# A change to a kernel

A Trainium2 kernel in raw Bass. Each change is traced through the code before it is run; then its result is given, and at the end why.

## The inputs

From the reference program:

~~~python
kernel_name = 'mk_flamingo_gated_d2_seqx_r8_cdb7c4'
~~~

The reference program's inputs, by name, type and shape:

~~~text
x: float32 [64, 128, 128]
ctx_1024: float32 [64, 120, 128]
mask_BxS2_if1: int32 [64, 120]
g_xattn: float32 [2]
g_ffn: float32 [2]
L0_xattn_ln_gamma: float32 [128]
L0_xattn_ln_beta: float32 [128]
L0_xattn_W_in: float32 [128, 1024]
L0_xattn_W_out: float32 [1024, 128]
L0_xattn_b_out: float32 [128]
L0_ffn_Wg_s: float32 [256, 128]
L0_ffn_Wu_s: float32 [256, 128]
L0_ffn_Wd_s: float32 [128, 256]
L0_ffn_Wg: float32 [8, 256, 128]
L0_ffn_Wu: float32 [8, 256, 128]
L0_ffn_Wd: float32 [8, 128, 256]
L0_ffn_Wr: float32 [8, 128]
L0_ffn_rb: float32 [8]
L1_xattn_Wq: float32 [128, 1024]
L1_xattn_bq: float32 [1024]
L1_xattn_Wk: float32 [128, 1024]
L1_xattn_bk: float32 [1024]
L1_xattn_Wv: float32 [128, 1024]
L1_xattn_bv: float32 [1024]
L1_xattn_Wo: float32 [1024, 128]
L1_xattn_bo: float32 [128]
L1_ffn_gate_w: float32 [8, 128]
L1_ffn_correction_bias: float32 [8]
L1_ffn_Wg: float32 [8, 128, 64]
L1_ffn_Wu: float32 [8, 128, 64]
L1_ffn_Wd: float32 [8, 64, 128]
L1_ffn_Wg_s: float32 [128, 64]
L1_ffn_Wu_s: float32 [128, 64]
L1_ffn_Wd_s: float32 [64, 128]
~~~

## The kernel

This version passes the check below. Parts that the changes do not touch are left out, as marked.

~~~python
from contextlib import ExitStack
import concourse.bass as bass
from concourse import mybir
F32 = mybir.dt.float32
I32 = mybir.dt.int32
ALU = mybir.AluOpType
ACT = mybir.ActivationFunctionType
AX_X = mybir.AxisListType.X
B, S, D = 64, 128, 128
SC = 120
H, DH = 16, 64
HD = H * DH
MT = HD // 128
NB = 4
G = B // NB
T = NB * S
TC = NB * SC
E = 8
I0 = 256
U0 = E + 1
U1 = E // 2 + 1
LN_EPS = 1e-5
COS_EPS = 1e-8
HALF_LOG_COS_EPS = -9.210340371976182
NORM2_MIN = 1e-19
MASKED = -1e30
ROUTE_SCALE = 2.5
HB = 4
BLK = NB * H // HB
A_BANKS, D_BANKS = 4, 3
RING = 4
A_JOBS = {"L0A": 2 + MT, "KT": 2 * NB, "L1": 2 + 2 * MT + BLK + 2 * NB, "R1": 1, "F0": 1 + 2 * U0,
          "F0K": 1 + 2 * U0 + 2 * NB, "F1": U1}
D_JOBS = {"L0A": 2 * NB, "Q": 1, "L0B": BLK + 2 * NB, "L1": 2 * NB + BLK, "R1": 1, "F0": 2 * U0 + U0,
          "F0K": 2 * U0 + U0, "F1": U1 + 2 * (U1 - 1) + 1}
M_JOBS = {"L0A": 1, "L0B": 1, "L1": 1, "F0": 1, "F0K": 1}
LN1 = {"stat": NB, "aggr": NB, "rstd": 2}
RAISED = {
# ... lines 39 to 53 left out
FIRST = [("N", 0), ("L0A", 0), ("KT", 0), ("Q", 0), ("L0B", 0), ("N", 1), ("L0A", 1), ("F0K", 0), ("Q", 1)]
LOOP = [("L0B", 1), ("N", 2), ("L1", 0), ("L0A", 2), ("R1", 0), ("F0K", 1), ("Q", 2), ("F1", 0)]
LAST = [("L0B", 1), ("L1", 0), ("R1", 0), ("F0", 1), ("F1", 0), ("L1", 1), ("R1", 1), ("F1", 1)]
TRIPS = G - 2
def raised(stages, sem):
    return sum(RAISED[s].get(sem, 0) for s, _ in stages)
class At:
    def __init__(self, section, index, t):
        self.section, self.index, self.t = section, index, t
    def stage(self):
        return self.section[self.index][0]
    def before(self):
        return At(self.section, self.index - 1, self.t)
    def latest(self, stage):
        return At(self.section, max(n for n in range(self.index) if self.section[n][0] == stage), self.t)
    def bank(self, done, banks, k):
        return (raised(self.section[:self.index], done) + k) % banks
    def freed(self, done, banks, k):
        return max(k - banks + 1, -raised(self.section[:self.index], done))
    def __call__(self, sem, k=0):
        if self.section is FIRST:
            return raised(FIRST[: self.index], sem) + k
        if self.section is LOOP:
            each = raised(LOOP, sem)
            n = raised(FIRST, sem) + raised(LOOP[: self.index], sem) + k
            return self.t * each + n if each else n
        return raised(FIRST, sem) + TRIPS * raised(LOOP, sem) + raised(LAST[: self.index], sem) + k
def run_stages(eng, programs):
    for n, (stage, d) in enumerate(FIRST):
        programs.get(stage, nothing)(d, At(FIRST, n, 0))
    with eng.Fori(0, TRIPS) as t:
        for n, (stage, d) in enumerate(LOOP):
            programs.get(stage, nothing)(t + d, At(LOOP, n, t))
    for n, (stage, d) in enumerate(LAST):
        programs.get(stage, nothing)(TRIPS + d, At(LAST, n, 0))
def nothing(g, at):
    pass
def s_job(n):
    return n + sum(1 for k in range(2 * NB) if 2 * k + 3 < n)
def av_job(k):
    return min(2 * k + 4, BLK) + k
def g0_job(with_kt, u, half=0):
    return 1 + 2 * u + half + (min(u, 2 * NB) if with_kt else 0)
def kt_job(j):
    return 3 * j + 3
T_LAG, AV_LAG = 4, 6
def t_job(n):
    return 2 + 2 * MT + n + sum(1 for k in range(2 * NB) if 2 * k + 1 + AV_LAG - 1 < n + T_LAG)
def ot_job(k):
    return 2 + 2 * MT + min(2 * k + AV_LAG - T_LAG + 1, BLK) + k
def u0_job(u, half):
    return half if u == 0 else 2 + 3 * (u - 1) + half
def y0_job(u):
    return 3 * u + 4 if u < U0 - 1 else 3 * u + 2
def u1_job(u):
    return (0, 1)[u] if u < 2 else 3 * u - 3
def y1_job(u, part=0):
    if u == 0:
        return 2
    return (3 * u + 1 if u < U1 - 1 else 3 * u) + part
def flamingo_kernel(nc, x, ctx_in, mask, g_xattn, g_ffn, ln_gamma, ln_beta, w_in, w_out, b_out,
                    w0g, w0u, w0d, w0r, r0b, wq, bq, wk, bk, wv, bv, wo, bo,
                    w1r, c1b, w1g, w1u, w1d, w1gs, w1us, w1ds, out, scratch):
    with ExitStack() as ctx:
        def sb(name, shape, dt=F32):
            return ctx.enter_context(nc.sbuf_tensor(name, shape, dt))
        def sem(name):
            return ctx.enter_context(nc.semaphore(name))
        win_sb = sb("win_sb", [128, HD])
        wout_sb = sb("wout_sb", [128, MT, D])
        wq_sb = sb("wq_sb", [128, HD])
        wk_sb = sb("wk_sb", [128, HD])
        wv_sb = sb("wv_sb", [128, HD])
        wo_sb = sb("wo_sb", [128, MT, D])
# ... lines 128 to 149 left out
        before = sb("before", [128, E, E])
# ... lines 151 to 157 left out
        maskb = sb("maskb", [128, NB, SC])
        x1 = sb("x1", [128, NB, D])
        x2 = sb("x2", [128, NB, D])
# ... lines 161 to 166 left out
        xn = {k: sb(f"xn_{k}", [128, NB, D]) for k in ("L0A", "F0", "L1", "F1")}
# ... lines 168 to 170 left out
        cT = sb("cT", [128, NB, SC])
        qT = sb("qT", [128, MT, T])
        kz = sb("kz", [128, NB, MT, 2, SC])
        v_sb = sb("v_sb", [SC, NB, HD])
# ... lines 175 to 184 left out
        er = sb("er", [128, RING, HB * S])
# ... lines 186 to 190 left out
        rmx = sb("rmx", [128, RING, HB])
        nmx = sb("nmx", [128, RING, HB])
# ... lines 193 to 214 left out
        PA = ctx.enter_context(nc.psum_tensor("PA", [128, A_BANKS, 512], F32))
        PD = ctx.enter_context(nc.psum_tensor("PD", [128, D_BANKS, 512], F32))
        PM = ctx.enter_context(nc.psum_tensor("PM", [128, 512], F32))
# ... lines 218 to 227 left out
        a_full, a_done = sem("a_full"), sem("a_done")
        d_full, d_done = sem("d_full"), sem("d_done")
        m_full, m_done = sem("m_full"), sem("m_done")
# ... lines 231 to 233 left out
        xn0_ready, xn1_ready, xn2_ready, xn3_ready = sem("xn0_ready"), sem("xn1_ready"), sem("xn2_ready"), sem("xn3_ready")
# ... lines 235 to 241 left out
        mask_ready = sem("mask_ready")
        rmax, exp_ready, rsum, pnorm = sem("rmax"), sem("exp_ready"), sem("rsum"), sem("pnorm")
# ... lines 244 to 250 left out
        SMALL = [(gamma_sb[:], ln_gamma.rearrange("(p a) -> p a", a=1)), (beta_sb[:], ln_beta.rearrange("(p a) -> p a", a=1)),
# ... lines 252 to 258 left out
        N_SMALL = 16 * len(SMALL)
# ... lines 260 to 265 left out
            def s_n(g, at):
                if at.index:
                    sp.wait_ge(res, at("res"))
                sp.dma_start(x_in[:], x_g[g]).then_inc(x_loaded, 16)
                sp.dma_start(c_in[:], c_g[g]).then_inc(c_loaded, 16)
            def load_logs(g, n):
                sp.dma_start(er[0:SC, n % RING, :].rearrange("p (h q) -> p h q", h=HB),
                             scratch[g, n * HB:(n + 1) * HB, :].unsqueeze(0)
                             .broadcast_to([SC, HB, S])).then_inc(zq_loaded[n % RING], 16)
# ... lines 275 to 291 left out
            def s_q(g, at):
                sp.wait_ge(d_done, at("d_done", 1))
                sp.dma_start(scratch[g], qrowT[:]).then_inc(scr_written, 16)
                sp.wait_ge(scr_written, at("scr", 16))
                for n in range(RING):
                    load_logs(g, n)
            def s_l0b(g, at):
                for k in range(2 * NB):
                    if k >= 2:
                        sp.wait_ge(d_done, at("d_done", av_job(k - 2) + 1))
                    rows = scratch[g, NB * H + k * 8:NB * H + k * 8 + 8, :].rearrange("(m r) q -> r m q", r=2)
                    for p in range(2):
                        sp.dma_start(ab[64 * p:64 * p + 64, k % 2, :, :],
                                     rows[p].unsqueeze(0).broadcast_to([64, NB, S])).then_inc(ab_loaded[k % 2], 16)
                    for n in (2 * k + RING, 2 * k + RING + 1):
                        if n < BLK:
                            sp.wait_ge(d_done, at("d_done", s_job(n - RING) + 1))
                            load_logs(g, n)
            def s_f0(g, at):
                if at.section is not FIRST:
                    sp.wait_ge(mask_ready, at("mask"))
                    sp.wait_ge(a_done, at("a_done"))
                sp.dma_start(c_raw[:], c_g[g]).then_inc(craw_loaded, 16)
                sp.dma_start(mask_in[:], mask_g[g].rearrange("(a n) -> a n", a=1).broadcast_to([128, TC])).then_inc(mask_loaded, 16)
            def s_f1(g, at):
                sp.wait_ge(d_done, at("d_done", D_JOBS["F1"]))
                sp.dma_start(out_g[g], y_out[:]).then_inc(out_written, 16)
# ... lines 319 to 321 left out
        N_CONST = 16
# ... lines 323 to 343 left out
            def rstd_of(at, k, n, src, dst, parts=128):
                pool.tensor_tensor(rst[0:parts, dst, :], src, eps4[0:parts, :], ALU.add).then_inc(rstd, 1)
                pool.wait_ge(rstd, at("rstd", k + 1))
                pool.tensor_tensor(rst[0:parts, dst, :], rst[0:parts, dst, :], minus_half[0:parts, :], ALU.pow).then_inc(rstd, 1)
# ... lines 348 to 360 left out
            def p_ln(at, slot):
                pool.wait_ge(aggr, at("aggr", NB))
                rstd_of(at, 0, 2, mv[:, (slot - 3) * NB:(slot - 2) * NB, 1], slot)
            def p_l0a(g, at):
                for m in range(MT):
                    pool.wait_ge(a_done, at("a_done", 2 + m + 1))
                    if m >= 2:
                        pool.wait_ge(qsq_used, at("qsq_used", m - 1))
                    pool.tensor_tensor(qsq[:, m % 2, :], qT[:, m, :], qT[:, m, :], ALU.mult).then_inc(qsq_ready, 1)
            def scale_values(at, job_of):
                pool.wait_ge(nrm, at("nrm"))
                for b in range(NB):
                    pool.wait_ge(a_full, at("a_full", job_of(2 * b + 1) + 1))
                    val = v_sb[:, b, :].rearrange("p (h d) -> p h d", h=H)
                    pool.tensor_tensor(val, val, rkh[:, b * H:(b + 1) * H].unsqueeze(2).broadcast_to([SC, H, DH]),
                                       ALU.mult).then_inc(vs_ready, 1)
            def p_kt(g, at):
                scale_values(at, lambda j: j)
            def p_l0b(g, at):
                pool.wait_ge(nrm, at("nrm"))
                for n in range(BLK):
                    pool.wait_ge(zq_loaded[n % RING], at("zq_in", 16 * (n // RING + 1)))
                    blk = er[0:SC, n % RING, :].rearrange("p (h q) -> p h q", h=HB)
                    pool.tensor_tensor(blk, blk, zk[:, n * HB:(n + 1) * HB].unsqueeze(2).broadcast_to([SC, HB, S]),
                                       ALU.add).then_inc(zadd, 1)
                p_ln(at, 5)
            def p_l1(g, at):
                for n in range(BLK):
                    blk = er[:, n % RING, 0:HB * SC].rearrange("p (h k) -> p h k", h=HB)
                    pool.wait_ge(rsum, at("rsum", n + 1))
                    pool.tensor_tensor(blk, blk, rrc[:, n % RING, :].unsqueeze(2).broadcast_to([128, HB, SC]),
                                       ALU.mult).then_inc(pnorm, 1)
                p_ln(at, 6)
            def p_f0(g, at):
                if at.stage() == "F0K":
                    scale_values(at, kt_job)
                p_ln(at, 7)
# ... lines 398 to 402 left out
            def bank(at, k):
                act.wait_ge(a_full, at("a_full", k + 1))
                return PA[:, at.bank("a_done", A_BANKS, k), :]
# ... lines 406 to 410 left out
                def square(b):
                    act.wait_ge(d_done, at("d_done", 2 * b + 2))
                    if b >= 1:
                        act.wait_ge(kn2_ready, at("kn2", b))
                    nc.scalar.activation(vsq[:], v_sb[:, b, :], ACT.Square).then_inc(vsq_ready, 1)
# ... lines 416 to 420 left out
            def keys(at, job, j):
                b, t0 = j // 2, 4 * (j % 2)
                src = bank(at, job)[:, 0:4 * SC].rearrange("p (t k) -> p t k", t=4)
                nc.scalar.activation(kz[0:64, b, t0:t0 + 4, 0, :], src[0:64], ACT.Copy)
                nc.scalar.activation(kz[64:128, b, t0:t0 + 4, 1, :], src[64:128], ACT.Copy).then_inc(a_done, 1)
            def a_kt(g, at):
                log_norms(at.latest("L0A"))
                for j in range(2 * NB):
                    keys(at, j, j)
            def log_norms(at):
                act.wait_ge(nrm, at("nrm", 2))
                nc.scalar.activation(lg2[:], n2[:], ACT.Ln).then_inc(logs, 1)
                act.wait_ge(logs, at("logs", 1))
                nc.scalar.activation(rn0[:], lg2[:], ACT.Exp, scale=-0.5).then_inc(logs, 1)
            def a_l0b(g, at):
                for n in range(BLK):
                    act.wait_ge(zadd, at("zadd", n + 1))
                    nc.scalar.activation(er[0:SC, n % RING, :], er[0:SC, n % RING, :], ACT.Tanh).then_inc(tanh_ready, 1)
# ... lines 439 to 483 left out
            def a_r1(g, at):
                nc.scalar.activation(xT3[:], bank(at, 0), ACT.Copy).then_inc(a_done, 1)
            def a_f1(g, at):
                if at.before().stage() == "R1":
                    act.wait_ge(d_done, at.before()("d_done", 1))
                    nc.scalar.activation(gth1[:], lgt1[:], ACT.Tanh, scale=0.5).then_inc(gate1_ready, 1)
                for j in range(U1):
                    if j >= 2:
                        act.wait_ge(d_done, at("d_done", u1_job(j - 2) + 1))
                    parts = 64 if j == 0 else 128
                    nc.scalar.activation(sg[0:parts, j % 2, :], bank(at, j)[0:parts, :], ACT.Silu).then_inc(a_done, 1)
            run_stages(act, {"L0A": a_l0a, "KT": a_kt, "F0K": a_f0, "L0B": a_l0b, "L1": a_l1, "R1": a_r1, "F0": a_f0, "F1": a_f1})
        @block.vector
        def _(dve):
# ... lines 498 to 503 left out
            def scale_ffn0():
                dve.wait_ge(w_ffn0, 48)
                nc.vector.tensor_scalar(w0d_sb[:], w0d_sb[:], gates[:, 2:3], None, ALU.mult).then_inc(scaled, 1)
            def scale_rest():
                dve.wait_ge(w_attn1, 64)
                nc.vector.tensor_scalar(wo_sb[:], wo_sb[:], gates[:, 1:2], None, ALU.mult).then_inc(scaled, 1)
                for m in range(MT):
                    nc.vector.tensor_copy(oT[:].rearrange("p a b q -> p (a b) q")[:, m, :],
                                          bv_sb[:, m:m + 1].broadcast_to([128, 128])).then_inc(bvb, 1)
                dve.wait_ge(w_ffn1, 16 * 7)
                nc.vector.tensor_scalar(w1d_sb[:], w1d_sb[:], gates[:, 3:4], None, ALU.mult).then_inc(scaled, 1)
                dve.wait_ge(bias1_full, 1)
                nc.vector.tensor_tensor(bias1_sb[:], PM[:, 0:D], bias1_sb[:], ALU.add).then_inc(scaled, 1)
            def bank(at, k):
                dve.wait_ge(d_full, at("d_full", k + 1))
                return PD[:, at.bank("d_done", D_BANKS, k), :]
            def row_stats(at, k, src, slot, parts):
                for b in range(NB):
                    nc.vector.bn_stats(stats[0:parts, slot + b, :], src[:, b, :]).then_inc(stat, 1)
                dve.wait_ge(stat, at("stat", k + NB))
                nc.vector.tensor_copy(held[0:parts, :], stats[0:parts, slot, 0:1])
                for b in range(NB):
                    nc.vector.bn_aggr(mv[0:parts, slot + b, :], stats[0:parts, slot + b, :]).then_inc(aggr, 1)
            def normalise(src, dst, slot, r, parts, ready):
                for b in range(NB):
                    nc.vector.tensor_scalar(dst[:, b, :], src[:, b, :], mv[0:parts, slot + b, 0:1],
                                            rst[0:parts, r, b:b + 1], ALU.subtract, ALU.mult).then_inc(ready, 1)
# ... lines 531 to 543 left out
            def v_l0a(g, at):
                def key_norms(b):
                    dve.wait_ge(vsq_ready, at("vsq", b + 1))
                    nc.vector.tensor_reduce(nw[0:SC, 1, b * H:(b + 1) * H],
                                            vsq[:].rearrange("p (h d) -> p h d", h=H), AX_X, ALU.add).then_inc(kn2_ready, 1)
# ... lines 549 to 569 left out
                dve.wait_ge(nrm, at("nrm", 5))
                nc.vector.scalar_tensor_tensor(qrow[:, 1, :], nw2[:, 0, :], 1.5, rn0[:, 0, :], ALU.add, ALU.mult).then_inc(nrm, 1)
                nc.vector.scalar_tensor_tensor(rkh[:], nw2[0:SC, 1, :], 1.5, rn0[0:SC, 1, :], ALU.add, ALU.mult).then_inc(nrm, 1)
                nc.vector.tensor_scalar(zk[:], lg2[0:SC, 1, :], 0.25, -HALF_LOG_COS_EPS, ALU.mult, ALU.add).then_inc(nrm, 1)
            def residual(at, src, bias, dst):
                dve.wait_ge(m_full, at("m_full", 1))
                nc.vector.tensor_tensor(dst[:], PM[:].rearrange("p (b d) -> p b d", b=NB), src[:], ALU.add).then_inc(m_done, 1)
                dve.wait_ge(m_done, at("m_done", 1))
                nc.vector.tensor_tensor(dst[:], dst[:], bias[:].unsqueeze(1).broadcast_to([128, NB, D]), ALU.add).then_inc(res, 1)
                dve.wait_ge(res, at("res", 1))
            def finish_norm(at, src, dst, r, ready):
                dve.wait_ge(rstd, at("rstd", 2))
                normalise(src, dst, (r - 3) * NB, r, 128, ready)
            def v_l0b(g, at):
                dve.wait_ge(scaled, 3)
                for s in range(BLK + 4):
                    if s < BLK:
                        dve.wait_ge(tanh_ready, at("tanh", s + 1))
                        nc.vector.scalar_tensor_tensor(pT[:, s % RING, :, :].rearrange("p h q -> p (h q)"),
                                                       er[0:SC, s % RING, :], 1.0, bank(at, s_job(s))[0:SC, :],
                                                       ALU.add, ALU.mult).then_inc(d_done, 1)
                    if s >= 3 and s % 2 == 1 and (s - 3) // 2 < 2 * NB:
                        k = (s - 3) // 2
                        dve.wait_ge(ab_loaded[k % 2], at("ab_in", 32 * (k // 2 + 1)))
                        nc.vector.tensor_tensor(oT[:, k % 2, :, :], bank(at, av_job(k)).rearrange("p (m q) -> p m q", m=NB),
                                                ab[:, k % 2, :, :], ALU.mult).then_inc(d_done, 1)
                residual(at, x_in, bias0_sb, x1)
                row_stats(at, 0, x1, 2 * NB, 128)
                if at.section is LAST:
                    finish_norm(at, x1, xn["F0"], 5, xn1_ready)
            def v_l1(g, at):
                for j in range(2 * NB):
                    b, half = j // 2, j % 2
                    nc.vector.tensor_copy(v_sb[:, b, half * 512:half * 512 + 512], bank(at, j)[0:SC, :]).then_inc(d_done, 1)
                dve.wait_ge(mask_loaded, at("mask_in"))
                nc.vector.tensor_scalar(maskb[:].rearrange("p b k -> p (b k)"), mask_in[:], 0.0, MASKED,
                                        ALU.is_equal, ALU.mult).then_inc(mask_ready, 1)
                dve.wait_ge(mask_ready, at("mask", 1))
                nc.vector.tensor_tensor(maskb[:], maskb[:], causal[:].unsqueeze(1).broadcast_to([128, NB, SC]),
                                        ALU.add).then_inc(mask_ready, 1)
                dve.wait_ge(mask_ready, at("mask", 2))
                for s in range(BLK + 2):
                    if s < BLK:
                        n, b = s, s * HB // H
                        blk = er[:, n % RING, 0:HB * SC].rearrange("p (h k) -> p h k", h=HB)
                        if n >= RING:
                            dve.wait_ge(a_full, at("a_full", t_job(n - RING) + 1))
                        nc.vector.tensor_tensor(blk, bank(at, 2 * NB + n)[:, 0:HB * SC].rearrange("p (h k) -> p h k", h=HB),
                                                maskb[:, b, :].unsqueeze(1).broadcast_to([128, HB, SC]),
                                                ALU.add).then_inc(d_done, 1)
                        dve.wait_ge(d_done, at("d_done", 2 * NB + n + 1))
                        nc.vector.tensor_reduce(rmx[:, n % RING, :], blk, AX_X, ALU.max).then_inc(rmax, 1)
                        dve.wait_ge(rmax, at("rmax", 2 * n + 1))
                        nc.vector.tensor_scalar(nmx[:, n % RING, :], rmx[:, n % RING, :], -DH ** -0.5, None, ALU.mult).then_inc(rmax, 1)
                    if s >= 2:
                        n = s - 2
                        dve.wait_ge(exp_ready, at("exp", n + 1))
                        nc.vector.reciprocal(rrc[:, n % RING, :], rsm[:, n % RING, :]).then_inc(rsum, 1)
                residual(at, x2, bias1_sb, x3)
                row_stats(at, 0, x3, 3 * NB, 128)
                if at.section is LAST:
                    finish_norm(at, x3, xn["F1"], 6, xn3_ready)
            def ranks(done, name, at, k, scores, tri, n, beats, ties):
                mine = scores[:, :, 0:n].unsqueeze(3).broadcast_to([128, NB, n, n])
                other = scores[:, :, 0:n].unsqueeze(2).broadcast_to([128, NB, n, n])
                tri_b = tri[:].unsqueeze(1).broadcast_to([128, NB, n, n])
                nc.vector.tensor_tensor(beats, other, mine, ALU.is_gt).then_inc(done, 1)
                nc.vector.tensor_tensor(ties, other, mine, ALU.is_ge).then_inc(done, 1)
                dve.wait_ge(done, at(name, k + 2))
                nc.vector.tensor_tensor(ties, ties, tri_b, ALU.mult).then_inc(done, 1)
                dve.wait_ge(done, at(name, k + 3))
                nc.vector.tensor_tensor(beats, beats, ties, ALU.max).then_inc(done, 1)
                dve.wait_ge(done, at(name, k + 4))
                nc.vector.tensor_reduce(rank[:, :, 0:n], beats, AX_X, ALU.add).then_inc(done, 1)
                dve.wait_ge(done, at(name, k + 5))
            pairs = biased[:].rearrange("p b (n r) -> p b n r", r=2)
            def flat(tile):
                return tile[:].rearrange("p b e -> p (b e)")
            def router0(at):
                dve.wait_ge(gate_ready, at("gate", 1))
                nc.vector.tensor_scalar(prob[:], gth[:], 0.5, 0.5, ALU.mult, ALU.add).then_inc(route, 1)
                dve.wait_ge(route, at("route", 1))
                ranks(route, "route", at, 1, prob, before, E, cmp_a[:], cmp_b[:])
                nc.vector.scalar_tensor_tensor(flat(cw0), flat(rank), 2.0, flat(prob), ALU.is_lt, ALU.mult).then_inc(route, 1)
                dve.wait_ge(route, at("route", 7))
            def router1(at):
                dve.wait_ge(gate1_ready, at("gate1", 1))
                nc.vector.tensor_scalar(prob1[:], gth1[:], 0.5, 0.5, ALU.mult, ALU.add).then_inc(route1, 1)
                dve.wait_ge(route1, at("route1", 1))
                nc.vector.tensor_tensor(biased[:], prob1[:], c1b_sb[:].unsqueeze(1).broadcast_to([128, NB, E]),
                                        ALU.add).then_inc(route1, 1)
                dve.wait_ge(route1, at("route1", 2))
                nc.vector.tensor_tensor(gsum[:], pairs[:, :, :, 0], pairs[:, :, :, 1], ALU.add).then_inc(route1, 1)
                dve.wait_ge(route1, at("route1", 3))
            def router1_groups(at):
                ranks(route1, "route1", at, 3, gsum, before4, E // 2, cmp_a[:, :, 0:E // 2, 0:E // 2], cmp_b[:, :, 0:E // 2, 0:E // 2])
                nc.vector.tensor_scalar(gsel[:], rank[:, :, 0:E // 2], 2.0, None, ALU.is_lt).then_inc(route1, 1)
                dve.wait_ge(route1, at("route1", 9))
                nc.vector.tensor_tensor(choice[:].rearrange("p b (n r) -> p b n r", r=2), pairs,
                                        gsel[:].unsqueeze(3).broadcast_to([128, NB, E // 2, 2]), ALU.mult).then_inc(route1, 1)
                dve.wait_ge(route1, at("route1", 10))
# ... lines 671 to 683 left out
            def v_f0(g, at):
                dve.wait_ge(m_full, at("m_full", 1))
                nc.vector.tensor_tensor(lgt[:], PM[:, 0:NB * E].rearrange("p (b e) -> p b e", b=NB),
                                        r0b_sb[:].unsqueeze(1).broadcast_to([128, NB, E]), ALU.add).then_inc(m_done, 1)
                for u in range(U0 + 1):
                    if u < U0:
                        for half in range(2):
                            dve.wait_ge(a_done, at("a_done", g0_job(at.stage() == "F0K", u, half) + 1))
                            nc.vector.tensor_tensor(hid[:, u % 2, half, :], bank(at, u0_job(u, half)), sg[:, half, :],
                                                    ALU.mult).then_inc(d_done, 1)
# ... lines 694 to 697 left out
                    if u >= 1:
                        y = bank(at, y0_job(u - 1)).rearrange("p (b d) -> p b d", b=NB)
                        if u == 1:
                            nc.vector.tensor_tensor(x2[:], y, x1[:], ALU.add).then_inc(d_done, 1)
                        else:
                            e = u - 2
                            dve.wait_ge(d_done, at("d_done", y0_job(e) + 1))
                            for b in range(NB):
                                add = nc.vector.scalar_tensor_tensor(x2[:, b, :], y[:, b, :], cw0[:, b, e:e + 1],
                                                                     x2[:, b, :], ALU.mult, ALU.add)
                            add.then_inc(d_done, 1)
                dve.wait_ge(d_done, at("d_done", D_JOBS["F0"]))
                row_stats(at, 0, x2, 4 * NB, 128)
                if at.section is LAST:
                    finish_norm(at, x2, xn["L1"], 7, xn2_ready)
            def v_q(g, at):
                nc.vector.tensor_copy(qrowT[:], bank(at, 0)[:, 0:128]).then_inc(d_done, 1)
                if at.before().stage() == "F0K":
                    finish_norm(at.before(), x2, xn["L1"], 7, xn2_ready)
                if at.section is FIRST and at.before().stage() == "F0K":
                    scale_rest()
            def v_r1(g, at):
                nc.vector.tensor_copy(lgt1[:], bank(at, 0)[:, 0:NB * E].rearrange("p (b e) -> p b e", b=NB)).then_inc(d_done, 1)
            def v_f1(g, at):
                for u in range(U1 + 1):
                    if u < U1:
                        parts = 64 if u == 0 else 128
                        dve.wait_ge(a_done, at("a_done", 1 + u))
                        nc.vector.tensor_tensor(hid[0:parts, u % 2, 0, :], bank(at, u1_job(u))[0:parts, :],
                                                sg[0:parts, u % 2, :], ALU.mult).then_inc(d_done, 1)
                    if u == 1:
                        if at.before().stage() == "R1":
                            router1(at.before())
                            router1_groups(at.before())
                            router1_experts(at.before())
                        y = bank(at, y1_job(0)).rearrange("p (b d) -> p b d", b=NB)
                        store_taken(g, at)
                        nc.vector.tensor_tensor(y_out[:], y, x3[:], ALU.add).then_inc(d_done, 1)
                    if u >= 2:
                        for part in range(2):
                            dve.wait_ge(d_done, at("d_done", y1_job(u - 2, part if u > 2 else 0) + 1))
                            y = bank(at, y1_job(u - 1, part)).rearrange("p (b e d) -> p b e d", b=2, e=2)
                            for r in range(2):
                                e = 2 * (u - 2) + r
                                for b in range(2):
# ... lines 743 to 745 left out
                                    last = r == 1 and b == 1
                                    step.then_inc(d_done if last else added, 1)
                                if r == 0:
                                    dve.wait_ge(added, at("added", 3 * (2 * (u - 2) + part) + 2))
            def store_taken(g, at):
                dve.wait_ge(out_written, at("out"))
            run_stages(dve, {"N": v_n, "L0A": v_l0a, "Q": v_q, "L0B": v_l0b, "L1": v_l1, "R1": v_r1, "F0": v_f0, "F0K": v_f0, "F1": v_f1})
        @block.tensor
        def _(pe):
            def a_bank(at, k, needs=-10 ** 6):
                done = at("a_done", max(at.freed("a_done", A_BANKS, k), needs))
                if at.section is not FIRST or done > 0:
                    pe.wait_ge(a_done, done)
                return PA[:, at.bank("a_done", A_BANKS, k), :]
            def d_bank(at, k, needs=-10 ** 6):
                done = at("d_done", max(at.freed("d_done", D_BANKS, k), needs))
                if at.section is not FIRST or done > 0:
                    pe.wait_ge(d_done, done)
                return PD[:, at.bank("d_done", D_BANKS, k), :]
            def m_bank(at):
                if not (at.section is FIRST and at.index == 1):
                    pe.wait_ge(m_done, at("m_done"))
                return PM
            def turn_tiles(at, k, src, parts, width):
                dst = a_bank(at, k)
                for b in range(NB):
                    last = pe.transpose(dst[:, b * width:b * width + width], src[:, b, :], ident[0:parts, 0:parts])
                last.then_inc(a_full, 1)
            def head_norms(at, m):
                if m == 0:
                    m_bank(at)
                pe.wait_ge(qsq_ready, at("qsq", m + 1))
                for b in range(NB):
                    last = pe.matmul(PM[:, b * H + 2 * m:b * H + 2 * m + 2], qsq[:, m % 2, b * S:(b + 1) * S], halves[:],
                                     start=True, stop=True)
                last.then_inc(m_full if m == MT - 1 else qsq_used, 1)
            def last_head_norms(at):
                head_norms(at, MT - 2)
                head_norms(at, MT - 1)
            def values(at, k, weights):
                b, half = k // 2, k % 2
                pe.matmul(d_bank(at, k)[0:SC, :], cT[:, b, :], weights[:, half * 512:half * 512 + 512],
                          start=True, stop=True).then_inc(d_full, 1)
            def t_l0a(g, at):
                if at.section is FIRST and at.index == 1:
                    pe.wait_ge(const, N_CONST)
                    pe.wait_ge(w_attn0, 32)
                pe.wait_ge(xn0_ready, at("xn0", -NB))
                turn_tiles(at, 0, xn["L0A"], 128, S)
                pe.wait_ge(xn0_ready, at("xn0"))
                turn_tiles(at, 1, c_in, SC, SC)
                for m in range(MT):
                    pe.matmul(a_bank(at, 2 + m, 1), win_sb[:, m * 128:(m + 1) * 128], xT[:], start=True, stop=True).then_inc(a_full, 1)
                    pe.wait_ge(a_done, at("a_done", 2))
                    values(at, m, win_sb)
                    if m >= 2:
                        head_norms(at, m - 2)
            def turn_keys(at, job, j):
                b, t0 = j // 2, 4 * (j % 2)
                dst = a_bank(at, job)
                for i in range(4):
                    last = pe.transpose(dst[:, i * SC:(i + 1) * SC], v_sb[:, b, (t0 + i) * 128:(t0 + i + 1) * 128],
                                        ident[0:SC, 0:SC])
                last.then_inc(a_full, 1)
            def t_kt(g, at):
                pe.wait_ge(d_done, at("d_done"))
                for j in range(2 * NB):
                    turn_keys(at, j, j)
                    if j == 1:
                        last_head_norms(at.latest("L0A"))
            def t_q(g, at):
                pe.wait_ge(nrm, at("nrm", -2))
                pe.transpose(d_bank(at, 0)[:, 0:128], qrow[:].rearrange("p a b -> p (a b)"), ident[:]).then_inc(d_full, 1)
                if at.section is FIRST and at.before().stage() == "F0K":
                    pe.wait_ge(scaled, 5)
# ... lines 821 to 828 left out
            def attention_out(dst, k):
                b = k // 2
                for i in range(8):
                    h = 8 * (k % 2) + i
                    last = pe.matmul(dst[64 * (i % 2):64 * (i % 2) + 64, (i // 2) * S:(i // 2 + 1) * S],
                                     v_sb[:, b, h * DH:(h + 1) * DH], pT[:, (2 * k + i // 4) % RING, i % 4, :],
                                     start=True, stop=True)
                return last
            def project_out(k, weights):
                b, half = k // 2, k % 2
                for i in range(4):
                    last = pe.matmul(PM[:, b * D:(b + 1) * D], oT[:, k % 2, i, :], weights[:, 4 * half + i, :],
                                     start=(half == 0 and i == 0), stop=(half == 1 and i == 3))
                return last
            def t_l0b(g, at):
                pe.wait_ge(scaled, 3)
                for s in range(BLK + 6):
                    if s < BLK:
                        b = s * HB // H
                        if s == 0:
                            pe.wait_ge(a_done, at("a_done"))
                        dst = d_bank(at, s_job(s))
                        for i in range(HB):
                            h = (s * HB + i) % H
                            last = pe.matmul(dst[0:SC, i * S:(i + 1) * S], kz[:, b, h // 2, h % 2, :],
                                             qT[:, h // 2, b * S:(b + 1) * S], start=True, stop=True)
                        last.then_inc(d_full, 1)
                    if s >= 5 and s % 2 == 1 and (s - 5) // 2 < 2 * NB:
                        k = (s - 5) // 2
                        if k == 0:
                            m_bank(at)
                        pe.wait_ge(d_done, at("d_done", av_job(k) + 1))
                        last = project_out(k, wout_sb)
                        if k == 2 * NB - 1:
                            last.then_inc(m_full, 1)
                    if s >= 3 and s % 2 == 1 and (s - 3) // 2 < 2 * NB:
                        k = (s - 3) // 2
                        pe.wait_ge(vs_ready, at("vs", 0))
                        dst = d_bank(at, av_job(k), s_job(2 * k + 1) + 1)
                        attention_out(dst, k).then_inc(d_full, 1)
            def t_l1(g, at):
                pe.wait_ge(craw_loaded, at("craw_in"))
                pe.wait_ge(xn2_ready, at("xn2"))
                turn_tiles(at, 0, xn["L1"], 128, S)
                turn_tiles(at, 1, c_raw, SC, SC)
                for m in range(MT):
                    pe.matmul(a_bank(at, 2 + 2 * m, 2), wq_sb[:, m * 128:(m + 1) * 128], xT[:], start=True,
                              stop=True).then_inc(a_full, 1)
                    pe.matmul(a_bank(at, 3 + 2 * m)[:, 0:TC], wk_sb[:, m * 128:(m + 1) * 128],
                              cT[:].rearrange("p b k -> p (b k)"), start=True, stop=True).then_inc(a_full, 1)
                    values(at, m, wv_sb)
                for s in range(BLK + AV_LAG + 2):
                    if s < BLK:
                        b = s * HB // H
                        if s == 0:
                            pe.wait_ge(a_done, at("a_done", 2 + 2 * MT))
                        dst = d_bank(at, 2 * NB + s)
                        for i in range(2):
                            t = (s * HB + 2 * i) % H // 2
                            last = pe.matmul(dst[:, i * 2 * SC:(i + 1) * 2 * SC], qT[:, t, b * S:(b + 1) * S],
                                             kz[:, b, t, :, :].rearrange("p r k -> p (r k)"), start=True, stop=True)
                        last.then_inc(d_full, 1)
                    if T_LAG <= s < BLK + T_LAG:
                        n = s - T_LAG
                        dst = a_bank(at, t_job(n))
                        pe.wait_ge(pnorm, at("pnorm", n + 1))
                        for i in range(HB):
                            last = pe.transpose(dst[0:SC, i * S:(i + 1) * S], er[:, n % RING, i * SC:(i + 1) * SC], ident[:])
                        last.then_inc(a_full, 1)
                    if s >= AV_LAG + 2 and s % 2 == 0 and (s - AV_LAG - 2) // 2 < 2 * NB:
                        k = (s - AV_LAG - 2) // 2
                        if k == 0:
                            m_bank(at)
                        pe.wait_ge(a_done, at("a_done", ot_job(k) + 1))
                        last = project_out(k, wo_sb)
                        if k == 2 * NB - 1:
                            last.then_inc(m_full, 1)
                    if s >= AV_LAG and s % 2 == 0 and (s - AV_LAG) // 2 < 2 * NB:
                        k = (s - AV_LAG) // 2
                        dst = a_bank(at, ot_job(k), t_job(2 * k + 1) + 1)
                        attention_out(dst, k).then_inc(a_full, 1)
            def router(dst, xT_of, weights):
                for b in range(NB):
                    last = pe.matmul(dst[:, b * E:(b + 1) * E], xT_of[:, b * S:(b + 1) * S], weights[:], start=True, stop=True)
                return last
            def t_f0(g, at):
                if at.section is FIRST:
                    pe.wait_ge(scaled, 4)
# ... lines 917 to 921 left out
                m_bank(at)
                pe.wait_ge(a_done, at("a_done", 1))
                router(PM, xTf, w0r_sb).then_inc(m_full, 1)
                for u in range(U0 + 1):
                    if u < U0:
                        w = U0 - 1 if u == 0 else u - 1
                        for half in range(2):
                            cols = slice(half * 128, half * 128 + 128)
                            pe.matmul(a_bank(at, g0_job(with_kt, u, half)), w0g_sb[:, w, cols], xTf[:], start=True, stop=True).then_inc(a_full, 1)
                            pe.matmul(d_bank(at, u0_job(u, half)), w0u_sb[:, w, cols], xTf[:], start=True, stop=True).then_inc(d_full, 1)
                    if with_kt and u < 2 * NB:
                        turn_keys(at, kt_job(u), u)
                    if u >= 1:
                        w = U0 - 1 if u == 1 else u - 2
                        dst = d_bank(at, y0_job(u - 1), u0_job(u - 1, 1) + 1)
                        for b in range(NB):
                            for half in range(2):
                                last = pe.matmul(dst[:, b * D:(b + 1) * D], hid[:, (u - 1) % 2, half, b * S:(b + 1) * S],
                                                 w0d_sb[:, w, half, :], start=(half == 0), stop=(half == 1))
                        last.then_inc(d_full, 1)
            def t_r1(g, at):
                pe.wait_ge(xn3_ready, at("xn3"))
                turn_tiles(at, 0, xn["F1"], 128, S)
                if at.before().stage() == "L0A":
                    last_head_norms(at.before())
                dst = d_bank(at, 0)
                pe.wait_ge(a_done, at("a_done", 1))
                router(dst, xT3, w1r_sb).then_inc(d_full, 1)
# ... lines 950 to 970 left out
def kernel(**inputs):
# ... lines 972 to 976 left out
    def rows(a):
        return a.reshape(MT, 128, -1).transpose(1, 0, 2)
    def pairs(a):
        return a.transpose(1, 0, 2).reshape(D, E // 2, 128)
    def up0(routed, shared):
        return _np.concatenate([routed, shared[None]]).transpose(2, 0, 1)
# ... lines 983 to 1000 left out
    args = {k: nc.dram_tensor(k, a.shape, _mybir.dt.from_np(a.dtype), kind="ExternalInput").ap() for k, a in arrays.items()}
    out = nc.dram_tensor("out", (B, S, D), F32, kind="ExternalOutput").ap()
    scratch = nc.dram_tensor("scratch", (G, 128, 128), F32, kind="Internal").ap()
# ... lines 1004 to 1007 left out
~~~

## The check

Each version is built for the chip and then run in the instruction-level simulator with its race detector on. The run must end, and the outputs must be finite and agree with the reference within bounds. A version can fail by a data race, a semaphore race, a deadlock, NaN or inf, wrong values, a read of memory that it has not written, or a refusal by the build. The simulator fills memory that was never written with NaN and refuses most reads of bytes that still belong to an earlier tile. The race detector takes semaphore waits and drains, with what follows from them, as order. Queue order serves between TensorE's matmuls and transposes, except in the row-tile case below; on another engine it does not order a compute instruction's write after an earlier compute instruction's read, whatever the distance. It also counts as data races, when nothing orders them, two engines on one PSUM bank and 32-partition quadrant, reads included; two matmuls from different row tiles of one tiling mode into one bank and quadrant; and two Pool instructions in which different Q7 cores both read or both write the same 16 partitions, the cores being counted from each operand's start partition. A wait on an engine's compute instruction covers its earlier compute instructions. Most reads of SBUF or PSUM bytes last written under another tensor's name are refused, padding included.

## Change 1, to the kernel above

~~~diff
--- before.py
+++ after.py
@@ -69,6 +69,8 @@
     def bank(self, done, banks, k):
         return (raised(self.section[:self.index], done) + k) % banks
     def freed(self, done, banks, k):
+        if not any(raised(section, done) % banks for section in (FIRST, LOOP)):
+            return k - banks + 1
         return max(k - banks + 1, -raised(self.section[:self.index], done))
     def __call__(self, sem, k=0):
         if self.section is FIRST:
@@ -96,6 +98,12 @@
     return 1 + 2 * u + half + (min(u, 2 * NB) if with_kt else 0)
 def kt_job(j):
     return 3 * j + 3
+def v1_job(j):
+    return j + (j > 4) + (j > 5)
+def s1_job(n):
+    return 2 * NB + n if n >= EARLY else (5, 7)[n]
+L0B_LATE = 2
+EARLY = 2
 T_LAG, AV_LAG = 4, 6
 def t_job(n):
     return 2 + 2 * MT + n + sum(1 for k in range(2 * NB) if 2 * k + 1 + AV_LAG - 1 < n + T_LAG)
@@ -598,29 +606,33 @@
                 if at.section is LAST:
                     finish_norm(at, x1, xn["F0"], 5, xn1_ready)
             def v_l1(g, at):
-                for j in range(2 * NB):
-                    b, half = j // 2, j % 2
-                    nc.vector.tensor_copy(v_sb[:, b, half * 512:half * 512 + 512], bank(at, j)[0:SC, :]).then_inc(d_done, 1)
                 dve.wait_ge(mask_loaded, at("mask_in"))
                 nc.vector.tensor_scalar(maskb[:].rearrange("p b k -> p (b k)"), mask_in[:], 0.0, MASKED,
                                         ALU.is_equal, ALU.mult).then_inc(mask_ready, 1)
                 dve.wait_ge(mask_ready, at("mask", 1))
                 nc.vector.tensor_tensor(maskb[:], maskb[:], causal[:].unsqueeze(1).broadcast_to([128, NB, SC]),
                                         ALU.add).then_inc(mask_ready, 1)
-                dve.wait_ge(mask_ready, at("mask", 2))
-                for s in range(BLK + 2):
+                def masked_scores(n):
+                    blk = er[:, n % RING, 0:HB * SC].rearrange("p (h k) -> p h k", h=HB)
+                    if n >= RING:
+                        dve.wait_ge(a_full, at("a_full", t_job(n - RING) + 1))
+                    nc.vector.tensor_tensor(blk, bank(at, s1_job(n))[:, 0:HB * SC].rearrange("p (h k) -> p h k", h=HB),
+                                            maskb[:, n * HB // H, :].unsqueeze(1).broadcast_to([128, HB, SC]),
+                                            ALU.add).then_inc(d_done, 1)
+                    dve.wait_ge(d_done, at("d_done", s1_job(n) + 1))
+                    nc.vector.tensor_reduce(rmx[:, n % RING, :], blk, AX_X, ALU.max).then_inc(rmax, 1)
+                    dve.wait_ge(rmax, at("rmax", 2 * n + 1))
+                    nc.vector.tensor_scalar(nmx[:, n % RING, :], rmx[:, n % RING, :], -DH ** -0.5, None, ALU.mult).then_inc(rmax, 1)
+                for j in range(2 * NB):
+                    b, half = j // 2, j % 2
+                    nc.vector.tensor_copy(v_sb[:, b, half * 512:half * 512 + 512], bank(at, v1_job(j))[0:SC, :]).then_inc(d_done, 1)
+                    if j == 4:
+                        dve.wait_ge(mask_ready, at("mask", 2))
+                    if j in (4, 5):
+                        masked_scores(j - 4)
+                for s in range(EARLY, BLK + 2):
                     if s < BLK:
-                        n, b = s, s * HB // H
-                        blk = er[:, n % RING, 0:HB * SC].rearrange("p (h k) -> p h k", h=HB)
-                        if n >= RING:
-                            dve.wait_ge(a_full, at("a_full", t_job(n - RING) + 1))
-                        nc.vector.tensor_tensor(blk, bank(at, 2 * NB + n)[:, 0:HB * SC].rearrange("p (h k) -> p h k", h=HB),
-                                                maskb[:, b, :].unsqueeze(1).broadcast_to([128, HB, SC]),
-                                                ALU.add).then_inc(d_done, 1)
-                        dve.wait_ge(d_done, at("d_done", 2 * NB + n + 1))
-                        nc.vector.tensor_reduce(rmx[:, n % RING, :], blk, AX_X, ALU.max).then_inc(rmax, 1)
-                        dve.wait_ge(rmax, at("rmax", 2 * n + 1))
-                        nc.vector.tensor_scalar(nmx[:, n % RING, :], rmx[:, n % RING, :], -DH ** -0.5, None, ALU.mult).then_inc(rmax, 1)
+                        masked_scores(s)
                     if s >= 2:
                         n = s - 2
                         dve.wait_ge(exp_ready, at("exp", n + 1))
@@ -712,7 +724,7 @@
                     finish_norm(at, x2, xn["L1"], 7, xn2_ready)
             def v_q(g, at):
                 nc.vector.tensor_copy(qrowT[:], bank(at, 0)[:, 0:128]).then_inc(d_done, 1)
-                if at.before().stage() == "F0K":
+                if at.section is FIRST and at.before().stage() == "F0K":
                     finish_norm(at.before(), x2, xn["L1"], 7, xn2_ready)
                 if at.section is FIRST and at.before().stage() == "F0K":
                     scale_rest()
@@ -733,6 +745,8 @@
                         y = bank(at, y1_job(0)).rearrange("p (b d) -> p b d", b=NB)
                         store_taken(g, at)
                         nc.vector.tensor_tensor(y_out[:], y, x3[:], ALU.add).then_inc(d_done, 1)
+                    if u == 2 and at.section is LOOP:
+                        finish_norm(at.latest("F0K"), x2, xn["L1"], 7, xn2_ready)
                     if u >= 2:
                         for part in range(2):
                             dve.wait_ge(d_done, at("d_done", y1_job(u - 2, part if u > 2 else 0) + 1))
@@ -782,9 +796,9 @@
             def last_head_norms(at):
                 head_norms(at, MT - 2)
                 head_norms(at, MT - 1)
-            def values(at, k, weights):
-                b, half = k // 2, k % 2
-                pe.matmul(d_bank(at, k)[0:SC, :], cT[:, b, :], weights[:, half * 512:half * 512 + 512],
+            def values(at, job, weights, j):
+                b, half = j // 2, j % 2
+                pe.matmul(d_bank(at, job)[0:SC, :], cT[:, b, :], weights[:, half * 512:half * 512 + 512],
                           start=True, stop=True).then_inc(d_full, 1)
             def t_l0a(g, at):
                 if at.section is FIRST and at.index == 1:
@@ -794,10 +808,14 @@
                 turn_tiles(at, 0, xn["L0A"], 128, S)
                 pe.wait_ge(xn0_ready, at("xn0"))
                 turn_tiles(at, 1, c_in, SC, SC)
+                if at.before().stage() == "L1":
+                    finish_l1(at.before())
+                if at.section is FIRST and at.index > 1:
+                    finish_l0b(at.latest("L0B"))
                 for m in range(MT):
                     pe.matmul(a_bank(at, 2 + m, 1), win_sb[:, m * 128:(m + 1) * 128], xT[:], start=True, stop=True).then_inc(a_full, 1)
                     pe.wait_ge(a_done, at("a_done", 2))
-                    values(at, m, win_sb)
+                    values(at, m, win_sb, m)
                     if m >= 2:
                         head_norms(at, m - 2)
             def turn_keys(at, job, j):
@@ -842,7 +860,7 @@
                 return last
             def t_l0b(g, at):
                 pe.wait_ge(scaled, 3)
-                for s in range(BLK + 6):
+                for s in range(BLK + 4):
                     if s < BLK:
                         b = s * HB // H
                         if s == 0:
@@ -853,41 +871,58 @@
                             last = pe.matmul(dst[0:SC, i * S:(i + 1) * S], kz[:, b, h // 2, h % 2, :],
                                              qT[:, h // 2, b * S:(b + 1) * S], start=True, stop=True)
                         last.then_inc(d_full, 1)
-                    if s >= 5 and s % 2 == 1 and (s - 5) // 2 < 2 * NB:
+                    if s >= 5 and s % 2 == 1 and (s - 5) // 2 < 2 * NB - L0B_LATE:
                         k = (s - 5) // 2
                         if k == 0:
                             m_bank(at)
                         pe.wait_ge(d_done, at("d_done", av_job(k) + 1))
-                        last = project_out(k, wout_sb)
-                        if k == 2 * NB - 1:
-                            last.then_inc(m_full, 1)
+                        project_out(k, wout_sb)
                     if s >= 3 and s % 2 == 1 and (s - 3) // 2 < 2 * NB:
                         k = (s - 3) // 2
                         pe.wait_ge(vs_ready, at("vs", 0))
                         dst = d_bank(at, av_job(k), s_job(2 * k + 1) + 1)
                         attention_out(dst, k).then_inc(d_full, 1)
+            def finish_l0b(at):
+                for k in range(2 * NB - L0B_LATE, 2 * NB):
+                    pe.wait_ge(d_done, at("d_done", av_job(k) + 1))
+                    last = project_out(k, wout_sb)
+                last.then_inc(m_full, 1)
+            def finish_l1(at):
+                pe.wait_ge(a_done, at("a_done", ot_job(2 * NB - 1) + 1))
+                project_out(2 * NB - 1, wo_sb).then_inc(m_full, 1)
             def t_l1(g, at):
                 pe.wait_ge(craw_loaded, at("craw_in"))
                 pe.wait_ge(xn2_ready, at("xn2"))
                 turn_tiles(at, 0, xn["L1"], 128, S)
                 turn_tiles(at, 1, c_raw, SC, SC)
+                if (at.section, at.index) != (LAST, 5):
+                    finish_l0b(at.latest("L0B"))
+                def scores(n):
+                    b = n * HB // H
+                    dst = d_bank(at, s1_job(n))
+                    if n < EARLY:
+                        pe.wait_ge(a_done, at("a_done", 2 + 4 * (n + 1)))
+                    for i in range(2):
+                        t = (n * HB + 2 * i) % H // 2
+                        last = pe.matmul(dst[:, i * 2 * SC:(i + 1) * 2 * SC], qT[:, t, b * S:(b + 1) * S],
+                                         kz[:, b, t, :, :].rearrange("p r k -> p (r k)"), start=True, stop=True)
+                    last.then_inc(d_full, 1)
                 for m in range(MT):
                     pe.matmul(a_bank(at, 2 + 2 * m, 2), wq_sb[:, m * 128:(m + 1) * 128], xT[:], start=True,
                               stop=True).then_inc(a_full, 1)
                     pe.matmul(a_bank(at, 3 + 2 * m)[:, 0:TC], wk_sb[:, m * 128:(m + 1) * 128],
                               cT[:].rearrange("p b k -> p (b k)"), start=True, stop=True).then_inc(a_full, 1)
-                    values(at, m, wv_sb)
-                for s in range(BLK + AV_LAG + 2):
+                    if m >= 2:
+                        values(at, v1_job(m - 2), wv_sb, m - 2)
+                    if m >= 6:
+                        scores(m - 6)
+                for j in (2 * NB - 2, 2 * NB - 1):
+                    values(at, v1_job(j), wv_sb, j)
+                for s in range(EARLY, BLK + AV_LAG + 2):
                     if s < BLK:
-                        b = s * HB // H
-                        if s == 0:
+                        if s == EARLY:
                             pe.wait_ge(a_done, at("a_done", 2 + 2 * MT))
-                        dst = d_bank(at, 2 * NB + s)
-                        for i in range(2):
-                            t = (s * HB + 2 * i) % H // 2
-                            last = pe.matmul(dst[:, i * 2 * SC:(i + 1) * 2 * SC], qT[:, t, b * S:(b + 1) * S],
-                                             kz[:, b, t, :, :].rearrange("p r k -> p (r k)"), start=True, stop=True)
-                        last.then_inc(d_full, 1)
+                        scores(s)
                     if T_LAG <= s < BLK + T_LAG:
                         n = s - T_LAG
                         dst = a_bank(at, t_job(n))
@@ -895,18 +930,18 @@
                         for i in range(HB):
                             last = pe.transpose(dst[0:SC, i * S:(i + 1) * S], er[:, n % RING, i * SC:(i + 1) * SC], ident[:])
                         last.then_inc(a_full, 1)
-                    if s >= AV_LAG + 2 and s % 2 == 0 and (s - AV_LAG - 2) // 2 < 2 * NB:
+                    if s >= AV_LAG + 2 and s % 2 == 0 and (s - AV_LAG - 2) // 2 < 2 * NB - 1:
                         k = (s - AV_LAG - 2) // 2
                         if k == 0:
                             m_bank(at)
                         pe.wait_ge(a_done, at("a_done", ot_job(k) + 1))
-                        last = project_out(k, wo_sb)
-                        if k == 2 * NB - 1:
-                            last.then_inc(m_full, 1)
+                        project_out(k, wo_sb)
                     if s >= AV_LAG and s % 2 == 0 and (s - AV_LAG) // 2 < 2 * NB:
                         k = (s - AV_LAG) // 2
                         dst = a_bank(at, ot_job(k), t_job(2 * k + 1) + 1)
                         attention_out(dst, k).then_inc(a_full, 1)
+                if at.section is LAST:
+                    finish_l1(at)
             def router(dst, xT_of, weights):
                 for b in range(NB):
                     last = pe.matmul(dst[:, b * E:(b + 1) * E], xT_of[:, b * S:(b + 1) * S], weights[:], start=True, stop=True)
~~~

### Trace

1. The hunks, in order.
 - `freed`: drops the clamp when both section totals divide by `banks` (waits on `a_done`, `d_done`).
 - `v1_job`, `s1_job`: new PD job numbers for L1; `L0B_LATE`, `EARLY`: counts of late L0B projections and early L1 score blocks.
 - `v_l1`: mask build before the value copies; score blocks 0 and 1 placed among them (`maskb`, `er`, `rmx`, `nmx`, PD).
 - `v_q`: `finish_norm` for `xn["L1"]` only in FIRST.
 - `v_f1`: that `finish_norm` at `u == 2` in LOOP (`xn2_ready`).
 - `values`: takes a job and an index.
 - `t_l0a`: calls `finish_l1` or `finish_l0b` after both `turn_tiles`.
 - `t_l0b`: last two `project_out` and the `m_full` increment leave for `finish_l0b` (PM, `oT`).
 - `t_l1`: calls `finish_l0b` after its `turn_tiles`; early scores; last `project_out` moves to `finish_l1`.

2. `freed`. A jobs in FIRST: L0A 10, KT 8, L0A 10, F0K 27, total 55, and 55 % 4 = 3, so PA keeps the clamp. D jobs in FIRST: 8 + 1 + 24 + 8 + 27 + 1 = 69, divisible by 3. LOOP: 24 + 24 + 8 + 1 + 27 + 1 + 14 = 99, divisible by 3. PD bank numbering therefore runs on across sections, and `k - 2` always names the last user of the bank. At LOOP index 0, job 0 waits for 69 - 2 = 67, and the job in that bank was number 66, whose completion makes 67. This closes, given that the unseen `RAISED` takes the job counts.

3. L1 job order. `v1_job` gives 0,1,2,3,4,6,8,9; `s1_job` gives 5,7, then 10 to 23. PE issues `values` 0 to 3 at m = 2 to 5, then value 4 (job 4) and scores 0 (job 5) at m = 6, value 5 (6) and scores 1 (7) at m = 7, then jobs 8 and 9. DVE takes 4, block 0, 6, block 1, 8, 9. The orders agree, 24 jobs in all.

4. Do the early scores read finished `qT` and `kz`? Block 0 uses t = 0, 1 and waits for `a_done` 2 + 4 = 6, which covers jobs 0 to 5, that is m = 0, 1. Block 1 uses t = 2, 3 and waits for 10, m = 0 to 3. The evacuation in `a_l1` is left out, but the counts fit one increment per job.

5. Mask and `er`. `maskb` is written after `mask_loaded`; its second write waits for `mask` + 1, and block 0 waits for `mask` + 2 at `j == 4`. Its earlier readers, the last L1's blocks, are covered by the own-engine wait `d_done ... s1_job(n) + 1`. `er` slot 0 was last read by `v_l0b`; the block 0 write follows `d_full` of job 5, whose matmul waited on `d_done` through job 3 of L1. Both close.

6. `finish_norm` moved in LOOP. F1 is index 7, after F0K and Q, and `xn2_ready` is next awaited at L1 in the following trip or in LAST. `at.latest("F0K")` gives index 5. DVE has no later reader in that trip. Closed.

7. PM and `oT` across the deferral. `t_l0b` projects k = 0 to 5 (s = 5 to 15) and attends up to k = 7 at s = 17; range 20 suffices. Slots 0 and 1 of `oT` hold k = 6 and 7 until `finish_l0b`. Batch 3 starts at k = 6 and stops at k = 7, in PE order. For L1, k = 6 stays in `t_l1` and k = 7 goes to `finish_l1`, before `head_norms(at, 0)` at m = 2, whose `m_bank` awaits the L1 residual. No group is disturbed.

8. Which instructions lie before each new `m_full` increment? In LOOP: L0B index 0, L1 index 2. Before `finish_l0b` PE waits for `craw_loaded` and `xn2_ready`, both from the previous trip or FIRST. Neither needs the current L0B residual. `finish_l1` at L0A waits first on `xn0_ready` of N at index 1, which precedes L1 on DVE. Closed for LOOP. In LAST, index 1 calls `finish_l0b`, index 5 skips it, and `finish_l1` runs inside L1; closed.

9. The same question in FIRST: N0, L0A0, KT, Q, L0B(0) at index 4, N(1) at index 5, L0A(1) at index 6. `t_l0a` at index 6 first executes `pe.wait_ge(xn0_ready, at("xn0", -NB))`, `turn_tiles(at, 0, ...)`, `pe.wait_ge(xn0_ready, at("xn0"))`, `turn_tiles(at, 1, c_in, ...)`. Only then comes `finish_l0b(at.latest("L0B"))`.
 What produces that `xn0`? The second group's `x_in` and `c_in` come from `s_n` at index 5, which starts with `sp.wait_ge(res, at("res"))`. At index 5 this count includes the one `res` increment of L0B(0), since `residual` itself waits for `at("res", 1)`.
 That increment is in `residual`, called at the end of `v_l0b`, behind `dve.wait_ge(m_full, at("m_full", 1))`. At index 4 the value is 2: one from L0A(0), given in `t_kt` by `last_head_norms`, and one for L0B(0). The second increment now stands only in `finish_l0b`.
 So PE waits for xn0 of N(1); N(1) waits for its load; SP waits for `res`; DVE waits for `m_full` = 2; and `m_full` = 2 is behind PE's wait.

10. Can a left-out line break the circle? `v_n` and `p_n` are not printed. The first wait at index 6 must cover N(1)'s normalised rows, because `xn["L0A"]` is transposed for group 1 right after it, and those rows come from `x_in`, which is not loaded while SP waits. DVE itself is also blocked inside `v_l0b` before it reaches `v_n` at index 5. The old code gave `m_full` inside `t_l0b`, ahead of index 6, so the circle is new. The `RAISED` table is unseen, but `at("xn0")` at index 6 counts both N stages on any reading that served the passing code. The Trainium skill's page on debugging hangs names an unsatisfiable set of semaphore waits as a usual cause of a hang; this is one.

11. Weighing. The renumbered jobs, the unclamped PD banks, the early scores and the moved norm all close. The circle in FIRST holds on every schedule, since each wait is in program order on its own queue, and it is reached before LOOP, where most of the other changed code runs. The version should stop at L0A(1) of the prologue with PE, DVE and SP waiting on each other.

Verdict before the run: it deadlocks (chance of passing: 4 in 100).

### Result

The version deadlocked.

~~~text
DeadlockException: Deadlock detected!
simulate(): machine quiescent with 38 timeline(s) still parked — deadlock:
  core 0 I-1113: parked on SemWait { wait: SyncWait { sync_type: semaphore, id: 110, ant_name: Some("a_full"), wait_mode: sem_ge_imm, wait_value: Some(19), wait_reg: None }, receive_overhead_ns: 8 }
  core 0 I-126: parked on SemWait { wait: SyncWait { sync_type: semaphore, id: 143, ant_name: Some("res"), wait_mode: sem_ge_imm, wait_value: Some(1), wait_reg: None }, receive_overhead_ns: 0 }
  core 0 I-2503: parked on SemWait { wait: SyncWait { sync_type: semaphore, id: 114, ant_name: Some("m_full"), wait_mode: sem_ge_imm, wait_value: Some(2), wait_reg: None }, receive_overhead_ns: 7 }
[cut]
~~~

## Trying a fix

Step 9 found this fault. `res` >= 1 is SP's wait in `s_n` for N(1), `m_full` >= 2 is DVE's in `residual` of L0B(0), and `a_full` >= 19 (10 + 8 + 1) is ACT's for L0A(1)'s first job. The message is cut before any PE `xn0_ready` wait.

~~~diff
--- before.py
+++ after.py
@@ -805,4 +805,6 @@
                     pe.wait_ge(const, N_CONST)
                     pe.wait_ge(w_attn0, 32)
+                if at.section is FIRST and at.index > 1:
+                    finish_l0b(at.latest("L0B"))
                 pe.wait_ge(xn0_ready, at("xn0", -NB))
                 turn_tiles(at, 0, xn["L0A"], 128, S)
@@ -811,6 +813,4 @@
                 if at.before().stage() == "L1":
                     finish_l1(at.before())
-                if at.section is FIRST and at.index > 1:
-                    finish_l0b(at.latest("L0B"))
                 for m in range(MT):
                     pe.matmul(a_bank(at, 2 + m, 1), win_sb[:, m * 128:(m + 1) * 128], xT[:], start=True, stop=True).then_inc(a_full, 1)
~~~

PE now raises `m_full` to 2 before it asks for N(1)'s rows, so `residual`, `res`, the load and `xn0_ready` can follow. The late projections need only `d_done` of L0B(0), and no count changes. In LOOP, `finish_l0b` in L1 precedes L0A's wait, so that path stays open. The remaining risk is a race or wait in LOOP or LAST, hidden by the early stop, especially in the left-out `a_l1` or from the unclamped PD waits. Chance of passing: 84 in 100.

The patched version passed the check.

The run confirms that raising `m_full` before the `xn0_ready` waits breaks the circle, and no second fault showed; the patched version was not run on a chip. It cures the fault and adds no wait. It gives up, in FIRST alone, the deferral behind the group-1 transposes; LOOP and LAST keep theirs. Assigning `a_full` 19 to ACT's first L0A(1) job rests on the left-out `a_l0a`. No other printed place needs mending.

## Why change 1 failed

The rule follows from program order: a queue must not wait for something that needs an increment standing later on that same queue. Before the change, `t_l0b` gave `m_full` after its last `project_out`, ahead of every wait of L0A(1). The Trainium skill's page on hangs lists unsatisfiable semaphore waits as a cause, so a chip would hang too (not run).

The trace in hindsight. The verdict was right. Step 9 decided it, and the result and the passing run bear it out. Step 5 has a false count: "waited on `d_done` through job 3 of L1". For job 5, `freed` gives 5 - 3 + 1 = 3, so the wait covers zero-based jobs 0 to 2; its conclusion stands, because any such count lies beyond all of L0B's jobs. The same step's "`er` slot 0 was last read by `v_l0b`" is false for L1 at LAST index 5: there the last readers are TensorE's transposes in L1 at index 1, which the wait on `d_full` of job 5 covers, since they come earlier on that queue. Steps 2, 9 and 10 rested on the unseen `RAISED` table and on `v_n` and `p_n`, step 4 on `a_l1`. Step 10's doubt whether a left-out line breaks the circle is settled by the deadlock. The early scores, bank numbering and moved norm stand unchanged in the patched version, which passed.

To carry over. When a semaphore increment is moved from one stage to a later stage's code, follow, in each section of the schedule, every wait the new position stands behind, and check that none of them depends on that increment, directly or through other queues.
